# A change to a kernel

A Trainium2 kernel in raw Bass for eight cores. Each change is traced through the code before it is run; then its result is given, and at the end why.

## The inputs

From the reference program:

~~~python
kernel_name = 'mk_flamingo_gated_d2_seqx_r4_c56b54'
~~~

The reference program's inputs, by name, type and shape, before any split over the cores:

~~~text
x: float32 [16, 112, 256]
ctx_768: float32 [16, 375, 192]
mask_BxS2_bk0: bool [16, 375]
g_xattn: float32 [2]
g_ffn: float32 [2]
L0_xattn_ln_x_g: float32 [192]
L0_xattn_ln_x_b: float32 [192]
L0_xattn_ln_l_g: float32 [256]
L0_xattn_ln_l_b: float32 [256]
L0_xattn_qn_g: float32 [64]
L0_xattn_kn_g: float32 [64]
L0_xattn_Wq: float32 [256, 256]
L0_xattn_Wkv: float32 [512, 192]
L0_xattn_Wlkv: float32 [512, 256]
L0_xattn_Wo: float32 [256, 256]
L0_xattn_bo: float32 [256]
L0_ffn_gate_query: float32 [16, 256]
L0_ffn_log_temp: float32 []
L0_ffn_w1: float32 [16, 256, 1024]
L0_ffn_b1: float32 [16, 1024]
L0_ffn_w2: float32 [16, 1024, 256]
L0_ffn_b2: float32 [16, 256]
L1_xattn_Wq: float32 [256, 256]
L1_xattn_bq: float32 [256]
L1_xattn_Wk: float32 [192, 256]
L1_xattn_bk: float32 [256]
L1_xattn_Wv: float32 [192, 256]
L1_xattn_bv: float32 [256]
L1_xattn_Wo: float32 [256, 256]
L1_xattn_bo: float32 [256]
L1_ffn_attn_norm_w: float32 [256]
L1_ffn_ffn_norm_w: float32 [256]
L1_ffn_wq: float32 [256, 256]
L1_ffn_wk: float32 [256, 256]
L1_ffn_wv: float32 [256, 256]
L1_ffn_wo: float32 [256, 256]
L1_ffn_router_w: float32 [256, 8]
L1_ffn_w1: float32 [8, 256, 512]
L1_ffn_w3: float32 [8, 256, 512]
L1_ffn_w2: float32 [8, 512, 256]
L1_ffn_freqs_cis: float32 [512, 16]
~~~

## The kernel

This version passes the check below. Parts that the changes do not touch are left out, as marked.

~~~python
from contextlib import ExitStack
import concourse.bass as bass
from concourse import mybir
F32 = mybir.dt.float32
F16 = mybir.dt.float16
U8 = mybir.dt.uint8
ALU = mybir.AluOpType
ACT = mybir.ActivationFunctionType
AX = mybir.AxisListType
CORES = 8
B_ALL = 16
B = B_ALL // CORES
S, D = 112, 256
C, CD = 375, 192
CT, CP = 3, 125
CF = CD // 2
DC = D // 128
# ... lines 18 to 21 left out
HG = 128 // PAD
E0, F0, CAP = 16, 1024, 64
SINKHORN = 6
# ... lines 25 to 28 left out
HIGH_BY = ["dve" if e >= RING and p == 3 else "act" for e in range(E0) for p in range(PIECES)]
LOW_BY = ["dve" if e >= RING and (p == 3 or (p == 2 and e % 2)) else "pool" for e in range(E0) for p in range(PIECES)]
LOADS = {"xa0": (0, 4), "route": (4, 6), "ex0": (6, E0)}
EARLY = {"xa0": range(0, 12), "route": range(12, RING * PIECES)}
M_STAGED = 2
M_LOADS = {"xa1": (0, 3), "sa": (3, 6), "ex1": (6, E1)}
M_PIECES = {"xa1": range(0, 3), "sa": range(3, 3 * 4), "ex1": range(3 * 4, 3 * E1)}
LN_EPS = 1e-5
RMS_EPS = 1e-6
# ... lines 38 to 46 stand in the diff
    ROWS[_name] = (sum(n for _, n in ROWS.values()), _n)
NCOLS = sum(n for _, n in COLS.values())
NROWS = sum(n for _, n in ROWS.values())
def widen(ap, axis, n):
    ap = ap.unsqueeze(axis)
    shape = list(ap.shape)
    shape[axis] = n
    return ap.broadcast_to(shape)
class Chain:
    def __init__(self, eng, sem, base=0):
        self.eng, self.sem, self.base, self.n = eng, sem, base, 0
    def __call__(self, instruction):
        self.n += 1
        instruction.then_inc(self.sem, 1)
        self.eng.wait_ge(self.sem, self.base + self.n)
class Core:
    def __init__(self, nc, inputs, out):
        self.nc, self.inp, self.out = nc, inputs, out
        self.stack, self.w0_stack, self.xa1_stack = ExitStack(), ExitStack(), ExitStack()
# ... lines 66 to 70 left out
    def col(self, name, c=0, n=1, parts=128):
        at = COLS[name][0] + c
        return self.cols[0:parts, at:at + n]
    def row(self, name, c=0, n=None, parts=S):
        at, width = ROWS[name]
        return self.rows[0:parts, at + c:at + c + (width - c if n is None else n)]
class Stage:
    def __init__(self, core, name):
        self.core, self.nc, self.name, self.stack = core, core.nc, name, ExitStack()
# ... lines 80 to 84 left out
    def sb(self, name, shape, dt=F32):
        return self.stack.enter_context(self.nc.sbuf_tensor(f"{self.name}_{name}", shape, dt))
    def bank(self, name, dt=F32, cols=512):
        return self.stack.enter_context(self.nc.psum_tensor(f"{self.name}_{name}", [128, cols], dt))
    def sem(self, name):
        self.core.spent.append(self.nc.alloc_semaphore(name=f"{self.name}_{name}"))
        return self.core.spent[-1]
def after(eng, sem, value):
    if not (isinstance(value, int) and value <= 0):
        eng.wait_ge(sem, value)
def nth(order, what, b, j=0):
    return [e for e in order if e[0] == what].index((what, b, j)) + 1
XA0_FRONT = [
    ("norm", 0, 0), ("cT", 0, 0), ("cT", 0, 1), ("xT", 0, 0), ("norm", 1, 0), ("kv", 0, 0), ("lat", 0, 0), ("once", 0, 0),
    ("kv", 0, 1), ("kv", 0, 2), ("cT", 1, 0), ("ssc", 0, 0), ("cT", 1, 1), ("xT", 1, 0), ("ssl", 0, 0), ("kv", 1, 0),
# ... lines 100 to 111 left out
XA0_PROJ = [e for e in XA0_ORDER if e[0] in ("xT", "kv", "lat")]
def xa0_at(what, b, j=0):
    return nth(XA0_ORDER, what, b, j)
def l0_xattn_stage(core):
    nc, inp = core.nc, core.inp
    def keep(name, shape, dt=F32):
        return core.stack.enter_context(nc.sbuf_tensor(name, shape, dt))
    core.stored = core.stack.enter_context(nc.semaphore("stored"))
    core.x = keep("x_tokens", [S, B, D])
    core.x_sums = keep("x_sums", [S, B, 6])
    core.ident = keep("ident", [128, 128])
    core.cols = keep("cols", [128, NCOLS])
# ... lines 124 to 130 stand in the diff
    with Stage(core, "xa0") as st:
        ctx = st.sb("ctx", [CP, B, CT, CD])
        csums = st.sb("csums", [CP, B, CT, 6])
        cmom, cve, crstd = st.sb("cmom", [CP, B, CT, 2]), st.sb("cve", [CP, B, CT]), st.sb("crstd", [CP, B, CT])
        xmom, xve, xrstd, xve2 = st.sb("xmom", [S, B, 2]), st.sb("xve", [S, B]), st.sb("xrstd", [S, B]), st.sb("xve2", [S, B])
        wkv_room = st.sb("wkv", [CP, 2, 2 * D])
# ... lines 137 to 145 left out
        cT = st.sb("cT", [CF, B, 2, C])
        xT = st.sb("xT", [128, B, DC, S])
# ... lines 148 to 163 left out
        add = ctx[0:S, 0, :, :].rearrange("p t d -> p (t d)")[:, 0:D]
# ... lines 165 to 170 left out
        (x_in, rows_in, cols_in, ident_in, wkv_in, wl_in, wo_in, mask_in, gate_ready, half_ready, stats, var_ready,
# ... lines 172 to 175 left out
         gates_in) = (st.sem(n) for n in
# ... lines 177 to 181 left out
        ctx_in = [st.sem(f"ctx_in{b}") for b in range(B)]
        core.w_in = [st.sem(f"w_in{n}") for n in range(SLOTS0)]
        core.high = {engine: st.sem(f"high_{engine}") for engine in ("act", "dve")}
        core.low = {engine: st.sem(f"low_{engine}") for engine in ("pool", "dve")}
# ... lines 186 to 189 left out
        def kT_parts(b, j):
            to, of = kT[:, b, 2 * j:2 * j + 2, :], kT_bank(j)
            tiles = CT * (CP + 1)
            return ((to[:, :, 0:C].rearrange("p h (t s) -> p h t s", t=CT),
                     of[:, :, 0:tiles].rearrange("p h (t s) -> p h t s", t=CT)[:, :, :, 0:CP]),
                    (to[:, :, C:KEYS0], of[:, :, tiles:tiles + S]))
        def per_head(a):
            return a.rearrange("p (h d) -> p h d", d=HD0)
        with nc.Block() as block:
            @block.sync
            def _(sp):
                def context(b):
                    sp.dma_start(ctx[:, b, :, :], inp["ctx"][b, :, :].rearrange("(t p) d -> p t d", p=CP))\
                      .then_inc(ctx_in[b], 16)
                context(0)
                sp.dma_start(core.ident[:], inp["ident"]).then_inc(ident_in, 16)
                sp.dma_start(wkv, inp["w0kv"].rearrange("(c p) n -> p c n", p=CF)).then_inc(wkv_in, 16)
                sp.dma_start(wl[:], inp["w0l"].rearrange("(c p) n -> p c n", p=128)).then_inc(wl_in, 16)
                context(1)
                sp.dma_start(masks[:].rearrange("p b c -> p (b c)"), inp["mask"].broadcast_to([S, B * C]))\
# ... lines 210 to 221 stand in the diff
                pool.wait_ge(half_ready, 1)
                def power(out, x, parts, n):
                    pool.tensor_tensor(out, x, core.half[0:parts, 0:n], ALU.pow).then_inc(rstd_ready, 1)
                pool.wait_ge(var_ready, 1)
                power(crstd[:, 0, :], cve[:, 0, :], CP, CT)
                pool.wait_ge(var_ready, 2)
                power(xrstd[:], xve[:], S, B)
                pool.wait_ge(var_ready, 3)
                power(xve2[:], xve2[:], S, B)
                pool.wait_ge(var_ready, 4)
                power(crstd[:, 1, :], cve[:, 1, :], CP, CT)
                for j in EARLY["xa0"]:
                    split_low(core, pool, j)
            @block.vector
            def _(dve):
                def moments(n, out, sums_of, xs):
                    for k, x in enumerate(xs):
# ... lines 239 to 241 left out
                    for k in range(len(xs)):
                        last = dve.bn_aggr(out(k), sums_of(k))
                    last.then_inc(stats, 1)
                    dve.wait_ge(stats, n + 2)
                def context_moments(n, b):
                    dve.wait_ge(ctx_in[b], 16)
# ... lines 248 to 254 stand in the diff
                        dve.tensor_scalar(cn[:, b, t, :], ctx[:, b, t, :], cmom[:, b, t, 0:1], crstd[:, b, t:t + 1],
                                          ALU.subtract, ALU.mult).then_inc(cn_ready, 1)
                context_moments(0, 0)
                dve.wait_ge(x_in, 16)
                moments(2, lambda b: xmom[:, b, :], lambda b: core.x_sums[:, b, :], [core.x[:, b, :] for b in range(B)])
                dve.tensor_scalar(xve[:], xmom[:, :, 1], LN_EPS, None, ALU.add).then_inc(var_ready, 1)
                normalise_context(0)
                dve.wait_ge(rstd_ready, 2)
# ... lines 263 to 266 left out
                dve.tensor_scalar(xve2[:], xve2[:], LN_EPS, None, ALU.add).then_inc(var_ready, 1)
                context_moments(6, 1)
                for what, b, j in XA0_ORDER:
                    if what == "norm":
                        if b == 0:
                            dve.wait_ge(rstd_ready, 3)
# ... lines 273 to 276 left out
                        dve.tensor_scalar(xn[:, b, :], core.x[:, b, :], xmom[:, b, 0:1], xrstd[:, b:b + 1],
                                          ALU.subtract, ALU.mult).then_inc(cn_ready, 1)
                    if what == "once":
# ... lines 280 to 288 left out
                        dve.tensor_scalar(bo[:], core.row("bo0"), core.gate[0:S, 0:1], None, ALU.mult).then_inc(const, 1)
# ... lines 290 to 366 left out
            def _(act):
# ... lines 368 to 374 left out
                highs = iter(EARLY["xa0"])
                act.wait_ge(cols_in, 16)
                for what, b, j in XA0_ORDER:
                    if what == "cT":
                        act.wait_ge(cT_written, at("cT", b, j))
                        act.activation(cT[:, b, j, :], trans[j][0:CF, 0:C], ACT.Identity,
                                       scale=core.col("lnx_g", j, parts=CF),
                                       bias=core.col("lnx_b", j, parts=CF)).then_inc(cT_ready, 1)
                    if what in ("xT", "kv", "lat"):
                        bank = proj[XA0_PROJ.index((what, b, j)) % 2]
                    if what == "xT":
                        act.wait_ge(xT_written, at("xT", b))
                        for c in range(DC):
                            last = act.activation(xT[:, b, c, :], bank[:, c * S:(c + 1) * S], ACT.Identity,
                                                  scale=core.col("lnl_g", c), bias=core.col("lnl_b", c))\
# ... lines 390 to 393 left out
                    if what == "lat":
                        of = (slice(0, 2 * D), slice(2 * D, 3 * D))[j]
# ... lines 396 to 421 left out
                    if what == "sc":
                        i = at("sc", b, j)
                        act.wait_ge(scores_ready, i)
                        act.activation(probs[:, i % 3, :], scores[:, i % 3, :], ACT.Exp, scale=-1.0,
                                       bias=top[:, b, j:j + 1], accum_out=total[:, b, j:j + 1]).then_inc(probs_ready, 1)
# ... lines 427 to 436 left out
            def _(pe):
                idc, ids = core.ident[0:CP, 0:CP], core.ident[0:S, 0:S]
                pe.wait_ge(ident_in, 16)
                for what, b, j in XA0_ORDER:
                    if what in ("xT", "kv", "lat"):
                        use = XA0_PROJ.index((what, b, j))
                        bank = proj[use % 2]
                        for kind, ready in (("xT", xT_ready), ("kv", kv_ready), ("lat", lat_ready)):
                            if use >= 2 and XA0_PROJ[use - 2][0] == kind:
                                of = XA0_PROJ[use - 2]
# ... lines 447 to 468 left out
                    if what == "lat":
# ... lines 470 to 472 left out
                        of = (slice(0, 2 * D), slice(2 * D, 3 * D))[j]
# ... lines 474 to 500 left out
                    if what == "sc":
                        i, of = at("sc", b, j), slice(j * S, (j + 1) * S)
# ... lines 503 to 508 left out
                    if what == "pt":
# ... lines 510 to 518 left out
                        pe.transpose(o[0:S, CT * S:(CT + 1) * S], probs[:, i % 3, C:KEYS0], ids).then_inc(pt_written, 1)
# ... lines 520 to 542 left out
def load_weights(core, sp, first, last):
    for e in range(first, last):
        earlier = [n for n in range(e) if SLOT[n] == SLOT[e]]
# ... lines 546 to 548 left out
        sp.dma_start(staged[:, 0:W0].rearrange("p (c f) -> p c f", f=F0),
                     core.inp["w1"][e, :, :].rearrange("(c p) f -> p c f", p=128)).then_inc(core.w_in[SLOT[e]], 16)
        sp.dma_start(staged[:, W0:2 * W0].rearrange("p (c f) -> p c f", f=D),
                     core.inp["w2"][e, :, :].rearrange("(c p) f -> p c f", p=128)).then_inc(core.w_in[SLOT[e]], 16)
def made_by(engines, engine, j):
    return engines[:j + 1].count(engine)
def wait_split(core, eng, e):
    for engine, low in core.low.items():
        after(eng, low, made_by(LOW_BY, engine, (e + 1) * PIECES - 1))
def split_high(core, eng, j, used=None):
    e, p = divmod(j, PIECES)
    at = slice(p * 2 * W0 // PIECES, (p + 1) * 2 * W0 // PIECES)
    eng.wait_ge(core.w_in[SLOT[e]], 32 * (SLOT[:e + 1].count(SLOT[e])))
    if used is not None:
        after(eng, used, e - RING + 1)
    to, staged = core.w0[:, e % RING, 0, at], core.w_staged[SLOT[e]][:, at]
    made = eng.tensor_copy(to, staged) if HIGH_BY[j] == "dve" else eng.activation(to, staged, ACT.Copy)
    made.then_inc(core.high[HIGH_BY[j]], 1)
def split_low(core, eng, j):
    e, p = divmod(j, PIECES)
    at = slice(p * 2 * W0 // PIECES, (p + 1) * 2 * W0 // PIECES)
    eng.wait_ge(core.high[HIGH_BY[j]], made_by(HIGH_BY, HIGH_BY[j], j))
    eng.tensor_tensor(core.w0[:, e % RING, 1, at], core.w_staged[SLOT[e]][:, at], core.w0[:, e % RING, 0, at],
                      ALU.subtract).then_inc(core.low[LOW_BY[j]], 1)
# ... lines 573 to 584 stand in the diff
MASK_ROOT = 32768.0
class ContextPrep:
    def __init__(self, core, st):
        nc = core.nc
        def keep(name, shape, dt=F32):
            return core.xa1_stack.enter_context(nc.sbuf_tensor(name, shape, dt, side="right"))
        self.core, self.inp = core, core.inp
        core.k1, core.k2 = (keep(n, [128, B, H1 // HG, C], F16) for n in ("k1", "k2"))
        core.v = keep("v", [CP, B, CT, H1, 2 * VW], F16)
        core.xa1_wq, core.xa1_wo = (keep(n, [128, DC, D]) for n in ("xa1_wq", "xa1_wo"))
# ... lines 595 to 597 left out
        self.cT = st.sb("cT", [CF, B, 2, 2, C], F16)
        self.khi, self.klow = (st.sb(n, [128, 3, C], F16) for n in ("khi", "klow"))
        self.banks = [st.bank(f"front{n}") for n in range(FRONT_BANKS)]
        (self.wkv_in, self.ctx_in, self.rest_in, self.whi_ready, self.wlo_ready, self.ones_ready, self.cT_written, self.cT_hi,
         self.cT_lo, self.k_written, self.khi_ready, self.klow_ready, self.k2_ready, self.k1_ready, self.v_written, self.v_hi,
         self.v_lo) = (st.sem(n) for n in
            "wkv_in ctx_in rest_in whi_ready wlo_ready ones_ready cT_written cT_hi cT_lo k_written khi_ready klow_ready "
            "k2_ready k1_ready v_written v_hi v_lo".split())
    def at(self, *event):
        return nth(CTX_EVENTS, *event)
    def bank(self, event):
        return self.banks[CTX_EVENTS.index(event) % FRONT_BANKS]
    def load(self, sp):
        sp.dma_start(self.wkv[:], self.inp["w1kv"].rearrange("(c p) n -> p c n", p=CF)).then_inc(self.wkv_in, 16)
# ... lines 612 to 614 left out
        for dst, src in ((self.core.xa1_wq, "w1q"), (self.core.xa1_wo, "w1o")):
            sp.dma_start(dst[:], self.inp[src].rearrange("(c p) n -> p c n", p=128)).then_inc(self.rest_in, 16)
    def pe(self, pe, event):
        what, b, j = event
        n = CTX_EVENTS.index(event)
        if n >= FRONT_BANKS:
            of = CTX_EVENTS[n - FRONT_BANKS]
            pe.wait_ge({"cT": self.cT_lo, "k": self.k1_ready, "v": self.v_lo}[of[0]], self.at(*of))
        bank, idc = self.bank(event), self.core.ident[0:CP, 0:CP]
        terms = [(c, w, z) for c in range(2) for w, z in ((self.wh, 0), (self.wh, 1), (self.wl, 0))]
        if what == "cT":
            pe.wait_ge(self.ctx_in, 16 * B)
            for t in range(CT):
                last = pe.transpose(bank[0:CF, t * CP:(t + 1) * CP], self.ctx[:, b, t, j * CF:(j + 1) * CF], idc)
            last.then_inc(self.cT_written, 1)
        if what == "k":
            pe.wait_ge(self.cT_lo, self.at("cT", b, 1))
            pe.wait_ge(self.wlo_ready, 1)
            for q, (c, w, z) in enumerate(terms):
                last = pe.matmul(bank[:, 0:C], w[:, c, j * 128:(j + 1) * 128], self.cT[:, b, c, z, :], start=(q == 0),
                                 stop=(q == len(terms) - 1))
            last.then_inc(self.k_written, 1)
        if what == "v":
            for q, (c, w, z) in enumerate(terms):
                last = pe.matmul(bank[0:CP, 0:D], self.cT[:, b, c, z, j * CP:(j + 1) * CP], w[:, c, H1 * PAD:],
                                 start=(q == 0), stop=(q == len(terms) - 1))
            last.then_inc(self.v_written, 1)
    def act(self, act, event):
        what, b, j = event
        n, bank = self.at(*event), self.bank(event)
        if what == "cT":
            act.wait_ge(self.cT_written, n)
            act.activation(self.cT[:, b, j, 0, :], bank[0:CF, 0:C], ACT.Copy).then_inc(self.cT_hi, 1)
        if what == "k":
            act.wait_ge(self.k_written, n)
            after(act, self.k2_ready, n - 3)
            act.activation(self.khi[:, n % 3, :], bank[:, 0:C], ACT.Identity, bias=self.core.col("bk", j))\
               .then_inc(self.khi_ready, 1)
        if what == "v":
            act.wait_ge(self.v_written, n)
            act.activation(self.core.v[:, b, j, :, 0:HD1], bank[0:CP, 0:D].rearrange("p (h d) -> p h d", d=HD1), ACT.Copy)\
               .then_inc(self.v_hi, 1)
    def pool(self, pool, event):
        what, b, j = event
        if what == "k":
            n = self.at(*event)
            second, first, place = (self.core.col("pad_masks", m) for m in range(3))
            pool.wait_ge(self.khi_ready, n)
            after(pool, self.k1_ready, n - 3)
            pool.tensor_scalar(self.klow[:, n % 3, :], self.khi[:, n % 3, :], second, 0.0, ALU.mult, ALU.add)\
                .then_inc(self.klow_ready, 1)
            pool.tensor_scalar(self.core.k2[:, b, j, :], self.khi[:, n % 3, :], first, place, ALU.mult, ALU.add)\
                .then_inc(self.k2_ready, 1)
    def dve(self, dve, event):
        what, b, j = event
        n, bank = self.at(*event), self.bank(event)
        if what == "cT":
            dve.wait_ge(self.cT_hi, n)
            dve.tensor_tensor(self.cT[:, b, j, 1, :], bank[0:CF, 0:C], self.cT[:, b, j, 0, :], ALU.subtract)\
               .then_inc(self.cT_lo, 1)
        if what == "k":
            dve.wait_ge(self.klow_ready, n)
            dve.scalar_tensor_tensor(out=self.core.k1[:, b, j, :], in0=bank[:, 0:C], scalar=self.core.col("bk", j),
                                     in1=self.klow[:, n % 3, :], op0=ALU.add, op1=ALU.subtract).then_inc(self.k1_ready, 1)
        if what == "v":
            dve.wait_ge(self.v_hi, n)
            dve.tensor_tensor(self.core.v[:, b, j, :, VW:VW + HD1], bank[0:CP, 0:D].rearrange("p (h d) -> p h d", d=HD1),
                              self.core.v[:, b, j, :, 0:HD1], ALU.subtract).then_inc(self.v_lo, 1)
# ... lines 683 to 690 stand in the diff
    core.gates = keep("gates", [S, BE])
    core.b1 = keep("b1", [128, E0, F0 // 128])
    core.b2 = keep("b2", [128, E0, D])
    with Stage(core, "route") as st:
        core.biases_in = st.sem("biases_in")
        prep = ContextPrep(core, st)
# ... lines 697 to 709 stand in the diff
        taken = st.sb("taken", [BE, S])
        order = st.sb("order", [BE, S])
# ... lines 712 to 721 stand in the diff
                prep.load(sp)
                sp.dma_start(core.b1[:].rearrange("p e f -> p (e f)"), inp["b1"]).then_inc(core.biases_in, 16)
                sp.dma_start(core.b2[:].rearrange("p e d -> p (e d)"), inp["b2"].broadcast_to([128, E0 * D]))\
                  .then_inc(core.biases_in, 16)
                load_weights(core, sp, *LOADS["route"])
                sp.wait_ge(prep.rest_in, 32)
            @block.gpsimd
            def _(pool):
                pool.wait_ge(var_ready, 1)
                pool.tensor_tensor(rstd[:], ve[:], core.half[0:S, 0:B], ALU.pow).then_inc(rstd_ready, 1)
                pool.memset(core.v[:, :, :, :, HD1:VW], 1.0)
                pool.memset(core.v[:, :, :, :, VW + HD1:2 * VW], 0.0)
# ... lines 734 to 748 stand in the diff
                for b in range(B):
# ... lines 750 to 756 stand in the diff
                    dve.tensor_scalar(xn[:, b, :], core.x[:, b, :], moments[:, b, 0:1], rstd[:, b:b + 1],
                                      ALU.subtract, ALU.mult).then_inc(normed, 1)
                dve.wait_ge(normed, B)
                dve.tensor_copy(core.norm_hi[:], xn[:]).then_inc(hi_ready, 1)
# ... lines 761 to 803 stand in the diff
                dve.tensor_copy(core.place[:], placeb[0:S, 0:BE])
                dve.tensor_scalar(core.gates[:], placeb[0:S, BE:2 * BE], core.gate[0:S, 2:3], None, ALU.mult)
# ... lines 806 to 840 stand in the diff
                ids, idr = core.ident[0:S, 0:S], core.ident[0:BE, 0:BE]
                for b in range(B):
                    pe.wait_ge(normed, b + 1)
                    for c in range(DC):
                        last = pe.transpose(xTb[:, (b * DC + c) * S:(b * DC + c + 1) * S], xn[:, b, c * 128:(c + 1) * 128], ids)
                    last.then_inc(xT_written, 1)
# ... lines 847 to 860 stand in the diff
    FC = F0 // 128
    SLOTS = B * CAP
    HALF_F = FC // 2
    AHEAD = RING - 2
    def pieces_of(e):
        return range(e * PIECES, (e + 1) * PIECES) if RING <= e < E0 else ()
    core.w_staged.append(keep("w0_staged2", [128, 2 * W0]))
    with Stage(core, "ex0") as st:
# ... lines 869 to 872 left out
        xT = st.sb("xT", [128, 2, 2, DC, SLOTS], F16)
# ... lines 874 to 882 left out
        (const, pick_ready, gat_written, xT_ready, gates_written, slot_gate_ready, pickT_written, pickT_ready,
         hid_written, h_ready, hi_ready, lo_ready, y_written, yf_ready, yhi_ready, ylo_ready, sc_written, x_updated) = (st.sem(n) for n in
# ... lines 885 to 887 left out
        with nc.Block() as block:
# ... lines 889 to 897 left out
            def _(dve):
                place = core.place[:].rearrange("p (b e) -> p e b", e=E0)
                for first, last in ((0, 1), (1, E0)):
                    n = last - first
                    dve.tensor_tensor(pick[:, first:last, :, :],
                                      core.row("iota").unsqueeze(1).unsqueeze(1).broadcast_to([S, n, B, CAP]),
                                      widen(place[:, first:last, :], 3, CAP), ALU.is_equal).then_inc(pick_ready, 1)
# ... lines 905 to 907 left out
                dve.tensor_tensor(gates16[:, :, 1:2], gates, gates16[:, :, 0:1], ALU.subtract).then_inc(const, 1)
                def split_hidden(e):
                    for half in range(2):
                        of = slice(half * HALF_F, (half + 1) * HALF_F)
                        dve.wait_ge(h_ready, FC * e + HALF_F * (half + 1))
                        after(dve, y_written, e - 1)
                        dve.tensor_copy(hh[:, e % 2, 0, of, :], h[:, e % 2, of, :]).then_inc(hi_ready, 1)
                        dve.wait_ge(hi_ready, 2 * e + half + 1)
                        dve.tensor_tensor(hh[:, e % 2, 1, of, :], h[:, e % 2, of, :], hh[:, e % 2, 0, of, :],
                                          ALU.subtract).then_inc(lo_ready, 1)
# ... lines 918 to 956 left out
            def _(act):
# ... lines 958 to 964 left out
                for i in range(E0 + 1):
                    highs = [j for j in pieces_of(i + AHEAD) if HIGH_BY[j] == "act"]
# ... lines 967 to 988 left out
            def _(pe):
# ... lines 990 to 1024 left out
                def scatter(e):
# ... lines 1026 to 1028 left out
                    for b in range(B):
                        of = slice(b * CAP, (b + 1) * CAP)
# ... lines 1031 to 1058 left out
def xa1_order():
# ... lines 1060 to 1062 left out
    def of(g, what, n=1, i=0):
        return [(what, groups[g][0], groups[g][1] * n + i)] if 0 <= g < len(groups) else []
    order = [("x", 0, 0), ("x", 1, 0), ("q", 0, 0), ("q1T", 0, 0)] + of(0, "max", HG, 0) + of(0, "max", HG, 1)
# ... lines 1066 to 1079 left out
def l1_xattn_stage(core, keep):
    nc, inp = core.nc, core.inp
    NC = H1 // HG
    W = HG * S
    wq, wo, k1, k2, v = core.xa1_wq, core.xa1_wo, core.k1, core.k2, core.v
    core.s_wqk, core.s_wv = keep("s_wqk", [128, DC, 2 * D]), keep("s_wv", [128, DC, D])
    core.s_wo, core.router = keep("s_wo", [128, DC, D]), keep("router", [128, DC, E1])
    core.freqs = keep("freqs", [S, HD1])
    core.q1, core.q2 = (keep(n, [S, B, NC, HG * DIAGONAL], F16) for n in ("q1", "q2"))
    q1, q2 = core.q1, core.q2
    core.s_kk, core.s_v = keep("s_kk", [S, B, 2, H1 * PAD], F16), keep("s_v", [S, B, H1, 2 * VW], F16)
    core.causal_heads, core.ident_scaled = keep("causal_heads", [S, W], F16), keep("ident_scaled", [S, W], F16)
    with Stage(core, "xa1") as st:
# ... lines 1093 to 1095 left out
        xT = st.sb("xT", [128, B, DC, S])
# ... lines 1097 to 1102 left out
        both = st.sb("both", [S, B, H1, HD1])
        heads = st.sb("heads", [S, B, D])
        headsT = st.sb("headsT", [128, B, DC, S])
        add = st.sb("add", [S, B, D])
# ... lines 1107 to 1138 left out
        with nc.Block() as block:
# ... lines 1140 to 1148 left out
            def _(pool):
# ... lines 1150 to 1164 left out
                lows = iter(M_PIECES["xa1"])
# ... lines 1166 to 1249 left out
            def _(act):
                act.preload_act_table_set("natural_log_exp_and_others")
                highs = iter(M_PIECES["xa1"])
# ... lines 1253 to 1278 left out
            def _(pe):
                ids, idh = core.ident[0:S, 0:S], core.identh[0:S, 0:S]
                for what, b, j in XA1_ORDER:
# ... lines 1282 to 1317 left out
                    if what == "pv":
# ... lines 1319 to 1323 left out
                        of = [(t, p) for t in range(CT) for p in (ph, pl)]
# ... lines 1325 to 1355 left out
def sa_order():
# ... lines 1357 to 1360 left out
    def of(g, what):
        return [(what, *groups[g])] if 0 <= g < len(groups) else []
    order = [(what, b, 0) for what in ("norm", "x") for b in range(B)]
# ... lines 1364 to 1381 left out
def l1_self_attn_stage(core, keep):
    nc = core.nc
    NC = H1 // HG
    W = HG * S
    core.base = keep("base", [S, B, D])
    core.hT = keep("hT", [128, 2, DC, B * S], F16)
    core.logits = keep("logits", [S, B, E1])
    wqk, wv, wo, router, freqs = core.s_wqk, core.s_wv, core.s_wo, core.router, core.freqs
    q1, q2, kk, v = core.q1, core.q2, core.s_kk, core.s_v
    with Stage(core, "sa") as st:
# ... lines 1392 to 1394 left out
        xT = st.sb("xT", [128, B, DC, S])
# ... lines 1396 to 1402 left out
        both = st.sb("both", [S, B, H1, HD1])
# ... lines 1404 to 1431 left out
        with nc.Block() as block:
# ... lines 1433 to 1436 left out
            def _(pool):
# ... lines 1438 to 1441 left out
                lows = M_PIECES["sa"]
# ... lines 1443 to 1448 left out
            def _(dve):
# ... lines 1450 to 1467 left out
                for what, b, j in SA_ORDER:
# ... lines 1469 to 1506 left out
                    if what == "max":
                        dve.wait_ge(max_written, at("max", b, j))
                        dve.tensor_reduce(diagonal(q2, b)[:, j * HG:(j + 1) * HG, HD1],
                                          bank_of("max", b, j)[0:S, 0:W].rearrange("p (i s) -> p i s", i=HG), AX.X, ALU.max,
                                          negate=True).then_inc(m_ready, 1)
# ... lines 1512 to 1554 left out
            def _(act):
                highs = iter(M_PIECES["sa"])
                for what, b, j in SA_ORDER:
                    if what == "x":
                        act.wait_ge(xT_written, at("x", b))
                        for c in range(DC):
                            act.activation(xT[:, b, c, :], bank_of("x", b)[:, c * S:(c + 1) * S], ACT.Copy,
                                           scale=core.col("attn_w", c)).then_inc(xT_ready, 1)
# ... lines 1563 to 1596 left out
                    if what == "hn":
                        act.wait_ge(hn_written, at("hn", b))
                        for c in range(DC):
                            act.activation(hTf[:, b, c, :], bank_of("hn", b)[:, c * S:(c + 1) * S], ACT.Copy,
                                           scale=core.col("ffn_w", c)).then_inc(hTf_ready, 1)
# ... lines 1602 to 1604 left out
            def _(pe):
                ids, idh = core.ident[0:S, 0:S], core.identh[0:S, 0:S]
# ... lines 1607 to 1616 left out
                for what, b, j in SA_ORDER:
                    if what in ("norm", "turn", "halves", "high", "low", "out"):
                        continue
                    bank, order = bank_of(what, b, j), taking[sa_banks(what, b)]
# ... lines 1621 to 1692 left out
def experts1_stage(core, keep):
    nc = core.nc
    FC = F1 // 128
    W = B * S
    place_mixture(core, keep, E1)
    with Stage(core, "ex1") as st:
# ... lines 1699 to 1703 left out
        split = st.sb("split", [128, 2, 2, FC, W], F16)
# ... lines 1705 to 1711 left out
        with nc.Block() as block:
# ... lines 1713 to 1724 left out
            def _(dve):
                step = Chain(dve, dve_step)
                def best(n):
# ... lines 1728 to 1784 left out
            def _(act):
# ... lines 1786 to 1796 left out
                highs = iter(M_PIECES["ex1"])
# ... lines 1798 to 1837 left out
def build(nc, inputs, out):
    core = Core(nc, inputs, out)
    with core.stack:
        with core.w0_stack:
            l0_xattn_stage(core)
            with ExitStack() as kept:
                def keep(name, shape, dt=F32):
                    return kept.enter_context(nc.sbuf_tensor(name, shape, dt))
# ... lines 1846 to 1848 left out
        with ExitStack() as kept:
            def keep(name, shape, dt=F32):
                return kept.enter_context(nc.sbuf_tensor(name, shape, dt))
            def signal(name):
                return kept.enter_context(nc.semaphore(name))
# ... lines 1854 to 1864 left out
def kernel(**inputs):
    import numpy as _np
# ... lines 1867 to 1869 left out
    def take(name):
        return _np.asarray(inputs[name])
    def column(a, parts):
        out = _np.zeros((128, a.size // parts), _np.float32)
        out[:parts] = a.reshape(-1, parts).T
        return out
    def doubled(a):
        heads = a.reshape(*a.shape[:-1], H1, 1, HD1)
        return _np.repeat(heads, 2, -2).reshape(*a.shape[:-1], H1 * PAD)
    places = _np.arange(128) % PAD
    cols = {
        "lnx_g": column(take("L0_xattn_ln_x_g"), CF), "lnx_b": column(take("L0_xattn_ln_x_b"), CF),
        "lnl_g": column(take("L0_xattn_ln_l_g"), 128), "lnl_b": column(take("L0_xattn_ln_l_b"), 128),
# ... lines 1883 to 1888 stand in the diff
        "bo0": take("L0_xattn_bo"), "bo1": take("L1_xattn_bo"), "bv1": take("L1_xattn_bv"), "bq1": take("L1_xattn_bq"),
        "iota": _np.arange(CAP, dtype=_np.float32), "qn_g": take("L0_xattn_qn_g"), "kn_g": take("L0_xattn_kn_g"),
    }
    wlkv = take("L0_xattn_Wlkv")
    arrays = {
# ... lines 1894 to 1896 left out
        "ident": _np.eye(128, dtype=_np.float32),
        "cols": _np.concatenate([cols[n] for n in COLS], 1),
        "rows": _np.concatenate([rows[n] for n in ROWS])[None, :],
        "w0kv": take("L0_xattn_Wkv").T,
        "w0l": _np.concatenate([wlkv[:D], take("L0_xattn_Wq"), wlkv[D:]]).T,
        "w0o": take("L0_xattn_Wo").T,
    }
    arrays.update(more_arrays(take, doubled, _np))
    arrays = {f"in_{n}": _np.ascontiguousarray(a) for n, a in arrays.items()}
    per_core = []
    for core in range(CORES):
        own = slice(core * B, (core + 1) * B)
        mine = dict(arrays)
        mine["in_x"] = _np.ascontiguousarray(arrays["in_x"][own])
        mine["in_ctx"] = _np.ascontiguousarray(arrays["in_ctx"][own])
        mine["in_mask"] = _np.ascontiguousarray(arrays["in_mask"][own].reshape(1, B * C))
# ... lines 1913 to 1932 left out
~~~

## The check

Each version is built for the chip and then run in the instruction-level simulator with its race detector on. The run must end, and the outputs must be finite and agree with the reference within bounds. A version can fail by a data race, a semaphore race, a deadlock, NaN or inf, wrong values, a read of memory that it has not written, or a refusal by the build. The simulator fills memory that was never written with NaN and refuses most reads of bytes that still belong to an earlier tile.

## Change 1, to the kernel above

~~~diff
--- before.py
+++ after.py
@@ -38,9 +38,10 @@
 RMS_MIN_SQ = 1e-16
 NEG = -1e9
 MASKED = 1e30
+FAR = 2.0 ** 100
 COLS, ROWS = {}, {}
 for _name, _n in (("lnx_g", 2), ("lnx_b", 2), ("lnl_g", 2), ("lnl_b", 2),
-                  ("bk", 4), ("pad_masks", 3), ("attn_w", 2), ("ffn_w", 2)):
+                  ("bk", 4), ("pad_masks", 3), ("attn_w", 2), ("ffn_w", 2), ("others", B)):
     COLS[_name] = (sum(n for _, n in COLS.values()), _n)
 for _name, _n in (("g_xattn", 2), ("g_ffn", 2), ("log_temp", 1), ("bo0", D), ("bo1", D), ("bv1", D), ("bq1", D),
                   ("iota", CAP), ("qn_g", HD0), ("kn_g", HD0)):
@@ -124,7 +125,7 @@
     core.rows = keep("rows", [128, NROWS])
     core.half = keep("minus_half", [128, 64])
     core.identh = keep("ident_half", [128, 128], F16)
-    core.gate_query = keep("gate_query", [128, DC, B, B * E0])
+    core.gate_query = keep("gate_query", [128, DC, E0])
     core.gate = keep("gate_tanh", [128, 4])
     core.w_staged = [core.w0_stack.enter_context(nc.sbuf_tensor(f"w0_staged{n}", [128, 2 * W0], F32)) for n in range(2)]
     core.w0 = core.w0_stack.enter_context(nc.sbuf_tensor("w0_split", [128, RING, 2, 2 * W0], F16))
@@ -210,12 +211,10 @@
                   .then_inc(mask_in, 16)
                 sp.dma_start(core.rows[:, 4:NROWS], inp["rows"][:, 4:NROWS].broadcast_to([128, NROWS - 4])).then_inc(rows_in, 16)
                 sp.dma_start(wo[:], inp["w0o"].rearrange("(c p) n -> p c n", p=128)).then_inc(wo_in, 16)
-                sp.wait_ge(zeroed, 2)
-                for b in range(B):
-                    sp.dma_start(core.gate_query[:, :, b, b * E0:(b + 1) * E0],
-                                 inp["gate_query"].rearrange("(c p) n -> p c n", p=128)).then_inc(gate_query_in, 16)
+                sp.dma_start(core.gate_query[:], inp["gate_query"].rearrange("(c p) n -> p c n", p=128))\
+                  .then_inc(gate_query_in, 16)
                 load_weights(core, sp, *LOADS["xa0"])
-                sp.wait_ge(gate_query_in, 16 * B)
+                sp.wait_ge(gate_query_in, 16)
             @block.gpsimd
             def _(pool):
                 pool.memset(core.half[:], -0.5).then_inc(half_ready, 1)
@@ -248,7 +247,6 @@
                     moments(n, lambda t: cmom[:, b, t, :], lambda t: csums[:, b, t, :], [ctx[:, b, t, :] for t in range(CT)])
                     dve.tensor_scalar(cve[:, b, :], cmom[:, b, :, 1], LN_EPS, None, ALU.add).then_inc(var_ready, 1)
                 dve.memset(ptb[0][:], 0.0).then_inc(zeroed, 1)
-                dve.memset(core.gate_query[:], 0.0).then_inc(zeroed, 1)
                 def normalise_context(b):
                     dve.wait_ge(rstd_ready, 1 if b == 0 else 4)
                     for t in range(CT):
@@ -573,12 +571,14 @@
 CTX_EVENTS = [("cT", b, c) for b in range(B) for c in range(2)]
 for _b in range(B):
     CTX_EVENTS += [("k", _b, c) for c in range(H1 // HG)] + [("v", _b, t) for t in range(CT)]
-ACT_PAUSE = {n + 1: event for n, event in enumerate(CTX_EVENTS) if n + 1 < 3 * SINKHORN}
-DVE_PAUSE = {n + (2 if event[0] == "cT" else 3): event for n, event in ACT_PAUSE.items()}
-ACT_LAST = CTX_EVENTS[len(ACT_PAUSE):]
-DVE_LEFT = [event for n, event in DVE_PAUSE.items() if n >= 3 * SINKHORN] + ACT_LAST
-DVE_BEFORE_TOP = [event for event in DVE_LEFT if event[0] == "v"][:1]
-DVE_LAST = [event for event in DVE_LEFT if event not in DVE_BEFORE_TOP]
+CTX_WITH_FIRST = [event for event in CTX_EVENTS if event[0] == "cT"]
+CTX_BEHIND = {2: ("k", 0, 0), 3: ("k", 0, 1), 4: ("k", 0, 2), 5: ("k", 0, 3)}
+CTX_LATE = [event for event in CTX_EVENTS if event not in CTX_WITH_FIRST and event not in CTX_BEHIND.values()]
+DVE_AFTER_V = {1: ("cT", 0, 0), 2: ("cT", 1, 0)}
+DVE_AFTER_U = {1: ("cT", 0, 1), 2: ("cT", 1, 1), 4: ("k", 0, 0), 5: ("k", 0, 1)}
+DVE_LEFT = [event for event in CTX_EVENTS if event not in DVE_AFTER_V.values() and event not in DVE_AFTER_U.values()]
+DVE_AFTER_TOP = {2 * n: event for n, event in enumerate(DVE_LEFT[:4])}
+DVE_LAST = DVE_LEFT[4:]
 FRONT_BANKS = 5
 VW = HD1 + 1
 DIAGONAL = 128 + PAD
@@ -683,8 +683,6 @@
 def routing_stage(core, keep):
     nc, inp = core.nc, core.inp
     BE = B * E0
-    BLK = 32
-    PADDED = 4 * BLK
     core.norm_hi = keep("norm_hi", [S, B, D], F16)
     core.norm_lo = keep("norm_lo", [S, B, D], F16)
     core.place = keep("place", [S, BE])
@@ -697,13 +695,13 @@
         moments, ve, rstd = st.sb("moments", [S, B, 2]), st.sb("ve", [S, B]), st.sb("rstd", [S, B])
         xn = st.sb("xn", [S, B, D])
         xT = st.sb("xT", [128, B, DC * S])
-        invt = st.sb("invt", [BE, 1])
-        rows = st.sb("rows", [BE, PADDED])
-        by_expert = st.sb("by_expert", [BLK, PADDED])
-        e = st.sb("e", [BLK, PADDED])
-        m, s, ln = (st.sb(n, [BLK, PADDED // E0]) for n in ("m", "s", "ln"))
-        v = st.sb("v", [BE, S])
-        um, us, ul = (st.sb(n, [BE, 1]) for n in ("um", "us", "ul"))
+        invt = st.sb("invt", [S, 1])
+        m, s, ln = (st.sb(n, [S, B]) for n in ("m", "s", "ln"))
+        d, e, t = (st.sb(n, [S, BE]) for n in ("d", "e", "t"))
+        um, us, u1 = (st.sb(n, [BE, 1]) for n in ("um", "us", "u1"))
+        kernelT, kernel = st.sb("kernelT", [BE, S]), st.sb("kernel", [S, BE])
+        first_u, u, v = st.sb("first_u", [BE, B]), st.sb("u", [BE, B]), st.sb("v", [S, B])
+        scaled = st.sb("scaled", [S, BE])
         aff = st.sb("aff", [BE, S])
         left = st.sb("left", [BE, S])
         best = st.sb("best", [BE, 8])
@@ -712,10 +710,17 @@
         ones = st.sb("ones", [BE, S])
         logits = st.bank("logits")
         xTb, placeb = st.bank("xTb"), st.bank("placeb")
-        (dve_step, normed, hi_ready, xT_written, xT_ready, logits_written, t_ready, u_ready,
-         e_ready, s_ready, l_ready, v_ready, ul_ready, aff_ready, place_written, tscale, var_ready, rstd_ready) = (
-            st.sem(n) for n in "dve_step normed hi_ready xT_written xT_ready logits_written t_ready u_ready "
-            "e_ready s_ready l_ready v_ready ul_ready aff_ready place_written tscale var_ready rstd_ready".split())
+        tTb, affTb, upb = xTb[0:BE, 0:S], placeb[0:BE, 4 * BE:4 * BE + S], xTb[0:BE, S:S + B]
+        vpb, kernelb = logits[0:S, BE:BE + B], placeb[0:S, 2 * BE:3 * BE]
+        others = core.col("others", 0, B, parts=BE)
+        (dve_step, normed, hi_ready, xT_written, xT_ready, logits_written, d_ready, e_ready, s_ready, l_ready, t_ready,
+         tT_written, um_ready, kernelT_ready, kernel_written, kernel_ready, u_ready, v_ready, vp_written, up_written,
+         scaled_ready, affT_written, order_ready, place_written, tscale, var_ready, rstd_ready) = (
+            st.sem(n) for n in "dve_step normed hi_ready xT_written xT_ready logits_written d_ready e_ready s_ready l_ready "
+            "t_ready tT_written um_ready kernelT_ready kernel_written kernel_ready u_ready v_ready vp_written up_written "
+            "scaled_ready affT_written order_ready place_written tscale var_ready rstd_ready".split())
+        def by_batch(a):
+            return a.rearrange("p (b e) -> p b e", e=E0)
         with nc.Block() as block:
             @block.sync
             def _(sp):
@@ -734,15 +739,10 @@
                 pool.wait_ge(prep.whi_ready, 1)
                 pool.tensor_tensor(prep.wl[:], prep.wkv[:], prep.wh[:], ALU.subtract).then_inc(prep.wlo_ready, 1)
                 lows = iter(EARLY["route"])
-                for i in range(SINKHORN):
-                    for n in range(3):
-                        if 3 * i + n in ACT_PAUSE:
-                            prep.pool(pool, ACT_PAUSE[3 * i + n])
-                    split_low(core, pool, next(lows))
-                for event in ACT_LAST:
+                for event in CTX_EVENTS:
                     prep.pool(pool, event)
-                for j in lows:
-                    split_low(core, pool, j)
+                    if event[0] == "k":
+                        split_low(core, pool, next(lows))
             @block.vector
             def _(dve):
                 step = Chain(dve, dve_step)
@@ -750,7 +750,6 @@
                     last = dve.bn_aggr(moments[:, b, :], core.x_sums[:, b, :])
                 step(last)
                 dve.tensor_scalar(ve[:], moments[:, :, 1], LN_EPS, None, ALU.add).then_inc(var_ready, 1)
-                dve.memset(rows[:], 0.0)
                 dve.memset(ones[:], 1.0)
                 dve.wait_ge(rstd_ready, 1)
                 for b in range(B):
@@ -761,43 +760,48 @@
                 dve.wait_ge(hi_ready, 1)
                 dve.tensor_tensor(core.norm_lo[:], xn[:], core.norm_hi[:], ALU.subtract)
                 dve.wait_ge(logits_written, 1)
-                dve.wait_ge(tscale, 1)
-                step(dve.tensor_scalar(rows[:, 0:S], logits[0:BE, 0:S], invt[:], None, ALU.mult))
-                def pause(n):
-                    if n in DVE_PAUSE:
-                        prep.dve(dve, DVE_PAUSE[n])
-                by3 = by_expert[:].rearrange("p (k e) -> p k e", e=E0)
-                for i in range(SINKHORN):
-                    step(dve.transpose(by_expert[:], rows[:]))
-                    step(dve.tensor_reduce(m[:], by3, AX.X, ALU.max))
-                    dve.tensor_tensor(by3, by3, widen(m[:], 2, E0), ALU.subtract).then_inc(t_ready, 1)
-                    pause(3 * i)
-                    dve.wait_ge(e_ready, i + 1)
-                    dve.tensor_reduce(s[:], e[:].rearrange("p (k e) -> p k e", e=E0), AX.X, ALU.add).then_inc(s_ready, 1)
-                    pause(3 * i + 1)
-                    dve.wait_ge(l_ready, i + 1)
-                    step(dve.tensor_tensor(by3, by3, widen(ln[:], 2, E0), ALU.subtract))
-                    step(dve.transpose(rows[:], by_expert[:]))
-                    dve.tensor_reduce(um[:], rows[:, 0:S], AX.X, ALU.max, negate=True).then_inc(u_ready, 1)
-                    pause(3 * i + 2)
-                    dve.wait_ge(ul_ready, i + 1)
-                    last = dve.tensor_scalar(rows[:, 0:S], rows[:, 0:S], um[:], ul[:], ALU.add, ALU.subtract)
-                    if i < SINKHORN - 1:
-                        step(last)
-                    else:
-                        last.then_inc(u_ready, 1)
-                for event in DVE_BEFORE_TOP:
-                    prep.dve(dve, event)
-                dve.wait_ge(aff_ready, 1)
-                step(dve.tensor_copy(left[:], aff[:]))
+                first = by_batch(logits[0:S, 0:BE])
+                step(dve.tensor_reduce(m[:], first, AX.X, ALU.max))
+                dve.tensor_tensor(by_batch(d[:]), first, widen(m[:], 2, E0), ALU.subtract).then_inc(d_ready, 1)
+                dve.wait_ge(e_ready, 1)
+                dve.tensor_reduce(s[:], by_batch(e[:]), AX.X, ALU.add).then_inc(s_ready, 1)
+                dve.wait_ge(l_ready, 1)
+                dve.scalar_tensor_tensor(out=by_batch(t[:]), in0=by_batch(d[:]), scalar=invt[:], in1=widen(ln[:], 2, E0),
+                                         op0=ALU.mult, op1=ALU.subtract).then_inc(t_ready, 1)
+                dve.wait_ge(tT_written, 1)
+                dve.tensor_reduce(um[:], tTb, AX.X, ALU.max, negate=True).then_inc(um_ready, 1)
+                dve.wait_ge(kernelT_ready, 1)
+                step(dve.tensor_scalar(first_u[:], others, us[:], None, ALU.add))
+                dve.reciprocal(u[:], first_u[:]).then_inc(u_ready, 1)
+                for i in range(1, SINKHORN):
+                    dve.wait_ge(vp_written, i)
+                    dve.reciprocal(v[:], vpb).then_inc(v_ready, 1)
+                    if i in DVE_AFTER_V:
+                        prep.dve(dve, DVE_AFTER_V[i])
+                    if i == SINKHORN - 1:
+                        dve.wait_ge(v_ready, i)
+                        dve.wait_ge(kernel_ready, 1)
+                        dve.tensor_tensor(by_batch(scaled[:]), by_batch(kernel[:]), widen(v[:], 2, E0), ALU.mult)\
+                           .then_inc(scaled_ready, 1)
+                    dve.wait_ge(up_written, i)
+                    dve.reciprocal(u[:], upb).then_inc(u_ready, 1)
+                    if i in DVE_AFTER_U:
+                        prep.dve(dve, DVE_AFTER_U[i])
+                dve.wait_ge(u_ready, SINKHORN)
+                step(dve.tensor_reduce(u1[:], u[:], AX.X, ALU.add))
+                dve.wait_ge(affT_written, 1)
+                step(dve.tensor_scalar(aff[:], affTb, u1[:], None, ALU.mult))
                 for r in range(CAP // 8):
-                    step(dve.max(best[:], left[:]))
-                    step(dve.match_replace(left[:], best[:], left[:], -1.0))
+                    of = left if r else aff
+                    step(dve.max(best[:], of[:]))
+                    step(dve.match_replace(left[:], best[:], of[:], -1.0))
+                    if r in DVE_AFTER_TOP:
+                        prep.dve(dve, DVE_AFTER_TOP[r])
                 step(dve.tensor_scalar(taken[:], left[:], 0.0, None, ALU.is_lt))
                 step(dve.tensor_tensor_scan(order[:], ones[:], taken[:], 0.0, ALU.mult, ALU.add))
                 step(dve.tensor_tensor(order[:], order[:], taken[:], ALU.mult))
-                dve.tensor_scalar(order[:], order[:], -1.0, None, ALU.add).then_inc(aff_ready, 1)
-                dve.tensor_tensor(taken[:], aff[:], taken[:], ALU.mult).then_inc(aff_ready, 1)
+                dve.tensor_scalar(order[:], order[:], -1.0, None, ALU.add).then_inc(order_ready, 1)
+                dve.tensor_tensor(taken[:], aff[:], taken[:], ALU.mult).then_inc(order_ready, 1)
                 for event in DVE_LAST:
                     prep.dve(dve, event)
                 dve.wait_ge(place_written, 2)
@@ -806,35 +810,26 @@
             @block.scalar
             def _(act):
                 act.preload_act_table_set("natural_log_exp_and_others")
-                act.activation(invt[:], core.row("log_temp", parts=BE), ACT.Exp, scale=-1.0).then_inc(tscale, 1)
+                act.activation(invt[:], core.row("log_temp"), ACT.Exp, scale=-1.0).then_inc(tscale, 1)
                 for b in range(B):
                     act.wait_ge(xT_written, B)
                     act.activation(xT[:, b, :], xTb[:, b * DC * S:(b + 1) * DC * S], ACT.Copy).then_inc(xT_ready, 1)
+                act.wait_ge(tscale, 1)
+                act.wait_ge(d_ready, 1)
+                act.activation(e[:], d[:], ACT.Exp, scale=invt[:]).then_inc(e_ready, 1)
+                act.wait_ge(s_ready, 1)
+                act.activation(ln[:], s[:], ACT.Ln).then_inc(l_ready, 1)
+                act.wait_ge(um_ready, 1)
+                act.activation(kernelT[:], tTb, ACT.Exp, bias=um[:], accum_out=us[:]).then_inc(kernelT_ready, 1)
+                act.wait_ge(kernel_written, 1)
+                act.activation(kernel[:], kernelb, ACT.Copy).then_inc(kernel_ready, 1)
                 act.wait_ge(prep.wkv_in, 16)
                 act.activation(prep.wh[:], prep.wkv[:], ACT.Copy).then_inc(prep.whi_ready, 1)
                 highs = iter(EARLY["route"])
-                for i in range(SINKHORN):
-                    act.wait_ge(t_ready, i + 1)
-                    act.activation(e[:], by_expert[:], ACT.Exp).then_inc(e_ready, 1)
-                    act.wait_ge(s_ready, i + 1)
-                    act.activation(ln[:], s[:], ACT.Ln).then_inc(l_ready, 1)
-                    for n in (3 * i, 3 * i + 1):
-                        if n in ACT_PAUSE:
-                            prep.act(act, ACT_PAUSE[n])
-                    act.wait_ge(u_ready, i + 1)
-                    act.activation(v[:], rows[:, 0:S], ACT.Exp, bias=um[:], accum_out=us[:]).then_inc(v_ready, 1)
-                    act.wait_ge(v_ready, i + 1)
-                    act.activation(ul[:], us[:], ACT.Ln).then_inc(ul_ready, 1)
-                    if 3 * i + 2 in ACT_PAUSE:
-                        prep.act(act, ACT_PAUSE[3 * i + 2])
-                    if i < SINKHORN - 1:
+                for event in CTX_EVENTS:
+                    prep.act(act, event)
+                    if event[0] == "k":
                         split_high(core, act, next(highs))
-                act.wait_ge(u_ready, SINKHORN + 1)
-                act.activation(aff[:], rows[:, 0:S], ACT.Exp).then_inc(aff_ready, 1)
-                for event in ACT_LAST:
-                    prep.act(act, event)
-                for j in highs:
-                    split_high(core, act, j)
                 act.preload_act_table_set("gelu_apprx_tanh_and_others")
             @block.tensor
             def _(pe):
@@ -847,14 +842,32 @@
                 for b in range(B):
                     pe.wait_ge(xT_ready, b + 1)
                     for c in range(DC):
-                        last = pe.matmul(logits[0:BE, 0:S], core.gate_query[:, c, b, :], xT[:, b, c * S:(c + 1) * S],
-                                         start=(b == 0 and c == 0), stop=(b == B - 1 and c == DC - 1))
+                        last = pe.matmul(logits[0:S, b * E0:(b + 1) * E0], xT[:, b, c * S:(c + 1) * S], core.gate_query[:, c, :],
+                                         start=(c == 0), stop=(c == DC - 1))
                 last.then_inc(logits_written, 1)
-                for event in CTX_EVENTS:
+                for event in CTX_WITH_FIRST:
                     prep.pe(pe, event)
-                pe.wait_ge(aff_ready, 2)
+                pe.wait_ge(t_ready, 1)
+                pe.transpose(tTb, t[:], ids).then_inc(tT_written, 1)
+                pe.wait_ge(kernelT_ready, 1)
+                pe.transpose(kernelb, kernelT[:], idr).then_inc(kernel_written, 1)
+                for i in range(1, SINKHORN):
+                    pe.wait_ge(u_ready, i)
+                    pe.matmul(vpb, kernelT[:], u[:], start=True, stop=True).then_inc(vp_written, 1)
+                    pe.matmul(upb, idr, others, start=True, stop=False)
+                    pe.wait_ge(kernel_ready, 1)
+                    pe.wait_ge(v_ready, i)
+                    pe.matmul(upb, kernel[:], v[:], start=False, stop=True).then_inc(up_written, 1)
+                    if i == SINKHORN - 1:
+                        pe.wait_ge(scaled_ready, 1)
+                        pe.transpose(affTb, scaled[:], ids).then_inc(affT_written, 1)
+                    if i in CTX_BEHIND:
+                        prep.pe(pe, CTX_BEHIND[i])
+                for event in CTX_LATE:
+                    prep.pe(pe, event)
+                pe.wait_ge(order_ready, 1)
                 pe.transpose(placeb[0:S, 0:BE], order[:], idr).then_inc(place_written, 1)
-                pe.wait_ge(aff_ready, 3)
+                pe.wait_ge(order_ready, 2)
                 pe.transpose(placeb[0:S, BE:2 * BE], taken[:], idr).then_inc(place_written, 1)
 def experts0_stage(core, keep):
     nc = core.nc
@@ -1883,6 +1896,7 @@
         "bk": column(doubled(take("L1_xattn_bk")), 128),
         "pad_masks": _np.stack([places >= HD1, places < HD1, places == HD1], 1).astype(_np.float32),
         "attn_w": column(take("L1_ffn_attn_norm_w"), 128), "ffn_w": column(take("L1_ffn_ffn_norm_w"), 128),
+        "others": _np.stack([_np.where(_np.arange(128) // E0 == b, 0.0, FAR) for b in range(B)], 1).astype(_np.float32),
     }
     rows = {
         "g_xattn": take("g_xattn"), "g_ffn": take("g_ffn"), "log_temp": take("L0_ffn_log_temp").reshape(1),
~~~

### Trace

1. Hunks in order.
- Constants: adds `FAR`, and column group `"others"` of width B = 2, so `NCOLS` goes 19 to 21.
- `gate_query` shrinks to [128, DC, E0].
- xa0 sync: one DMA into `gate_query`, no `zeroed` wait, final wait 16 instead of 32. xa0 vector: drops the `gate_query` memset and its `zeroed` increment.
- Event tables: new PE and DVE placements of the 18 context events.
- Route: new tiles, views inside banks `logits`, `xTb`, `placeb`, and 27 semaphores for 18. Pool, DVE, ACT and PE streams are rewritten: Sinkhorn in a linear form with matmuls.
- Host: builds `others`.

2. Is `gate_query` fully written before use? DMA `(c p) n -> p c n` with n = 16 fills [128, 2, 16]; `sp.wait_ge(gate_query_in, 16)` holds the stage until it lands. The removed memset fed `zeroed` to 2, and the printed wait for 2 goes with it. The ptb memset still gives 1. Other waits on `zeroed` are left out, so none is claimed.

3. `others` column: `_np.stack([...], 1)` gives [128, 2], 0 where partition // 16 == b, else 2^100. `COLS` order sets the concatenation, and B exists at the module level. The `cols` load was in xa0. `col("others", 0, B, parts=BE)` is [32, 2]. `core.row("log_temp")` now reads 112 partitions of column 4; the load `rows[:, 4:NROWS]` covers 128.

4. Logits: lhsT `xT[:, b, ...]` [128, 112], rhs [128, 16], out [112, 16] at columns 0:16, then 16:32. The b = 1 start clears bits over the whole bank; could it spoil b = 0? By the Trainium skill's PSUM page only bits are cleared, not data, and group 0 has already ended at c = 1. Harmless.

5. Front chain. DVE max `m` is stepped; `d` uses one PSUM operand. ACT waits `tscale`, `d_ready`, and writes e = exp(invt·d). DVE sums `s`; ACT logs it; DVE forms t = d·invt − ln, all in SBUF. `d` is reread by DVE after `e_ready`, which follows `d_ready`, so that read is ordered. PE transposes t [112, 32] with 112×112 `ids` into `tTb` [32, 112]; the ACT copies out of that bank ended before `xT_ready` 2. `um` by DVE, then ACT exp behind `um_ready`: the two PSUM reads cannot overlap.

6. PSUM places. `tTb` is columns 0:112 of xTb and `upb` 112:114. `vpb` is logits 32:34. placeb holds order 0:32, taken 32:64, `kernelb` 64:96, `affTb` 128:240. None overlap. Banks: three plus FRONT_BANKS 5 make eight.

7. Loop, i = 1. PE waits `u_ready` 1, writes `vpb` = kernelT.T @ u ([32,112],[32,2] to [112,2]). It then opens `upb` with idr @ others before v is ready. Could anyone still be reading xTb? ACT's exp ended at `kernelT_ready`, before `u_ready` 1. For i = 2, DVE's read of `upb` is the instruction that raises `u_ready` to 2. Closed. The second matmul, start=False, adds kernel.T @ v after `kernel_ready` and `v_ready` 1; PE issues no other matmul into xTb between them, so the bits stay set.

8. Overwrites of v and u. DVE rewrites v at i after `vp_written` i, and it had waited for `up_written` i−1, the last PE reader. It rewrites u after `up_written` i, and `vp_written` i was waited for already. PE rewrites `vpb` at i+1 after both `v_ready` i and `u_ready` i+1. Nothing is left open here.

9. Last trip, i = 5. DVE: v, waits `v_ready` 5 and `kernel_ready`, `scaled`, then `up_written` 5, u, `u_ready` = 1 + 5 = 6 = SINKHORN. PE: vp, up, `scaled_ready`, transpose to `affTb`. PE's up does not need `scaled`, and `scaled` does not need up. No cycle. ACT's read of `kernelb` in placeb ended at `kernel_ready`.

10. Arithmetic. First u = 1/us for own experts, 2^-100 elsewhere. Five more passes make six. aff = K·v·u, with v and u from trip five. Foreign terms: 0·2^100 = 0 in the identity matmul, and reciprocals are finite. Could a `vpb` row underflow? K = exp(t − max t) is at least exp(t), and each token's best expert has at least 1/16; us is between 1 and 112. No zero denominator. Summing u adds 2^-100 only.

11. Event order. PE: cT ×4, then k00 at i = 2, k01, k02, k03, then v00 onward: the order of `CTX_EVENTS`. DVE: cT00 and cT01 in trip 1, cT10 and cT11 in trip 2, k00 in 4, k01 in 5, k02, k03, v00, v01 at r = 0, 2, 4, 6, then the rest. Every counter rises in the expected sequence.

12. Deadlock trial. DVE cT00 in trip 1 needs `cT_hi` 1: ACT reaches it after `kernel_written`, which PE issues before the loop. PE k00 at i = 2 needs `cT_lo` 2, done in DVE's trip 1, and `wlo_ready` from Pool behind `whi_ready`. DVE k00 in trip 4 needs `klow_ready` 1, fed from PE's trip 2. k01 in trip 5 needs Pool past `split_low`, which needs ACT's split after k00; its weights come by DMA. Pool k03 waits `k1_ready` 1, given in trip 4. PE k03 (index 7) waits `cT_lo` 3, from trip 2. v01 (index 9) waits `k1_ready` 1. PE's last, v12 (index 17), waits `k1_ready` 6, which DVE gives in `DVE_LAST` before waiting on `place_written`. The streams all advance.

13. Splits: `next(highs)` and `next(lows)` run once per k, 2·4 = 8 times. `EARLY["route"]` is range(12, RING·PIECES). The old Pool loop took six without exhausting it, so at least 18 pieces bound it; with PIECES 4, RING is 5 or more. RING 5 gives exactly 8. RING's line is left out. LOADS ending at 6 for route agrees with five in the ring and one staged. More than 8 would leave pieces unsplit; no printed line shows that.

14. Top-k: at r = 0 `aff` is read and `left` written whole, both stepped; later rounds use `left`. `order_ready` 1 and 2 replace `aff_ready` 2 and 3. DVE finished with `affTb` before order existed, so PE's placeb transposes meet no reader. Space: 512-byte tiles give way to tiles of 448 bytes or less, and `gate_query` loses 384 bytes. Nine more semaphores against the 256 on the core, of which some are reserved; the stage's release of them is left out.

15. Forecast: no fault found in the printed lines. The riskiest new access is the early `upb` start matmul into a bank others read; `pe.wait_ge(u_ready, i)` closes it. What remains uncertain is the hidden RING and the semaphore total. The version is expected to pass.

Verdict before the run: it passes the check (chance of passing: 86 in 100).

### Result

The version passed the check. It also gave the right result on a Trainium2 chip.

## Why change 1 passed

A near version failed with a data race:

~~~text
PsumBankConflict: PSUM bank conflict (core 0): PE WRITE(route_xTb) and the earlier DVE READ(route_xTb) both use PSUM bank 6, partitions 0-31, and nothing orders them: the earlier instruction is DVE instruction #130 and engine PE is only synchronized with DVE instructions through #129.
Prior Instruction I-849 : DVE Reciprocal wait:S[route_up_written]>=5 out=[dt.float32@route_u_set:[[2, 32], [1, 2]]] in=[dt.float32@route_xTb_set+224:[[512, 32], [1, 2]]]  update:S[route_u_ready]++1
[cut]
~~~

From that version to this one:

~~~diff
--- before.py
+++ after.py
@@ -711,5 +711,5 @@
         logits = st.bank("logits")
         xTb, placeb = st.bank("xTb"), st.bank("placeb")
-        tTb, affTb, upb = xTb[0:BE, 0:S], xTb[0:BE, S:2 * S], xTb[0:BE, 2 * S:2 * S + B]
+        tTb, affTb, upb = xTb[0:BE, 0:S], placeb[0:BE, 4 * BE:4 * BE + S], xTb[0:BE, S:S + B]
         vpb, kernelb = logits[0:S, BE:BE + B], placeb[0:S, 2 * BE:3 * BE]
         others = core.col("others", 0, B, parts=BE)
~~~

The weakest place is the last trip, i = 5. After `pe.matmul(upb, ...)` raises `up_written`, PE waits only for `scaled_ready` and issues `pe.transpose(affTb, scaled[:], ids)`. DVE raises `scaled_ready` before `dve.reciprocal(u[:], upb)`, so nothing orders that read against the transpose.

The near version placed `affTb` at `xTb[0:BE, S:2 * S]`, in the bank that also holds `upb`. The message names exactly that reader: the Reciprocal waiting for `route_up_written` >= 5, DVE #130, with PE synchronized only through #129, likely the `scaled` multiply. The PE writer is not printed, but the reader waits for `up_written` 5, and the only PE write into `xTb` after that matmul is the `affTb` transpose. Disjoint columns do not help: the message works by bank 6 and partitions 0-31, and the Trainium skill's PSUM page says a different address in the same bank and quadrant still collides.

This version has `affTb` at `placeb[0:BE, 4 * BE:4 * BE + S]`, columns 128 to 240. The earlier reader of placeb is ACT's copy of `kernelb`, and PE passed `pe.wait_ge(kernel_ready, 1)` before the transpose. DVE reads `affTb` after `affT_written`; PE's next write there waits for `order_ready`, raised later by DVE. The reciprocal may now overlap the transpose, because they use different banks.

The trace in hindsight. Steps 6 and 9 decide it: step 6 puts `affTb` in placeb, and step 9 notes that "ACT's read of `kernelb` in placeb ended at `kernel_ready`". Step 14 closes the later placeb writes. No step says that DVE's last reciprocal on `upb` is unordered with the transpose and harmless only because the banks differ. Step 15 ranked the early `upb` matmul as riskiest; its closing wait holds, but the near version broke at trip five instead. Step 13 rested on the left-out `RING` line, and steps 2 and 14 left the other `zeroed` waits and the semaphore release open. The simulator pass settles these for the simulator, and the correct chip run shows that this version worked there.

To carry over. When a change packs several views into one PSUM bank, check each new TensorE write against every other engine's read of that bank and quadrant, not only of the same columns, and find the wait that orders the two or confirm that the banks differ.
